# Pacing of the embedding-row gathers issued from the GpSimd queue

A Trainium2 kernel in raw Bass, reviewed for correctness before it was run.

## The reference

~~~python
import numpy as np
import jax
import jax.numpy as jnp
def _softmax(x, axis=-1):
    return jax.nn.softmax(x, axis=axis)
def _gelu(x):
    return jax.nn.gelu(x, approximate=True)
def _silu(x):
    return jax.nn.silu(x)
def _sigmoid(x):
    return jax.nn.sigmoid(x)
def _layernorm(x, axis=-1, eps=1e-05):
    m = jnp.mean(x, axis=axis, keepdims=True)
    v = jnp.var(x, axis=axis, keepdims=True)
    return (x - m) / jnp.sqrt(v + eps)
def _scatter_add(tgt, idx, src, axis=0):
    return tgt.at[idx].add(src)
def _segment_sum(src, seg, n):
    return jax.ops.segment_sum(src, seg, n)
kernel_name = 'mk_dlrm_tower_d1_rec_r8_cc8c44'
def setup_inputs(seed: int=0):
    np.random.seed(seed)
    _w = jnp.asarray
    def _rec_inputs():
        import jax
        import jax.numpy as jnp
        _tk = jax.random.key(seed)
        dense_ctx = jax.random.normal(jax.random.fold_in(_tk, 190), (512, 16), jnp.float32)
        ids = jnp.stack([jax.random.randint(jax.random.fold_in(_tk, 200 + f), (512,), 0, v, jnp.int32) for f, v in enumerate([125000, 12500, 12500, 1250, 1000, 1250, 1000, 1000, 1000, 1250, 1250, 1000, 1000, 1250, 1250, 1000, 1250, 12500, 1250, 1250, 1000, 1000, 1250, 12500, 12500, 12500, 12500])], axis=1)
        tbl_0 = 0.05 * jax.random.normal(jax.random.fold_in(_tk, 500 + 0), (125000, 128), jnp.float32)
        tbl_1 = 0.05 * jax.random.normal(jax.random.fold_in(_tk, 500 + 1), (12500, 128), jnp.float32)
        tbl_2 = 0.05 * jax.random.normal(jax.random.fold_in(_tk, 500 + 2), (12500, 128), jnp.float32)
        tbl_3 = 0.05 * jax.random.normal(jax.random.fold_in(_tk, 500 + 3), (1250, 128), jnp.float32)
        tbl_4 = 0.05 * jax.random.normal(jax.random.fold_in(_tk, 500 + 4), (1000, 128), jnp.float32)
        tbl_5 = 0.05 * jax.random.normal(jax.random.fold_in(_tk, 500 + 5), (1250, 128), jnp.float32)
        tbl_6 = 0.05 * jax.random.normal(jax.random.fold_in(_tk, 500 + 6), (1000, 128), jnp.float32)
        tbl_7 = 0.05 * jax.random.normal(jax.random.fold_in(_tk, 500 + 7), (1000, 128), jnp.float32)
        tbl_8 = 0.05 * jax.random.normal(jax.random.fold_in(_tk, 500 + 8), (1000, 128), jnp.float32)
        tbl_9 = 0.05 * jax.random.normal(jax.random.fold_in(_tk, 500 + 9), (1250, 128), jnp.float32)
        tbl_10 = 0.05 * jax.random.normal(jax.random.fold_in(_tk, 500 + 10), (1250, 128), jnp.float32)
        tbl_11 = 0.05 * jax.random.normal(jax.random.fold_in(_tk, 500 + 11), (1000, 128), jnp.float32)
        tbl_12 = 0.05 * jax.random.normal(jax.random.fold_in(_tk, 500 + 12), (1000, 128), jnp.float32)
        tbl_13 = 0.05 * jax.random.normal(jax.random.fold_in(_tk, 500 + 13), (1250, 128), jnp.float32)
        tbl_14 = 0.05 * jax.random.normal(jax.random.fold_in(_tk, 500 + 14), (1250, 128), jnp.float32)
        tbl_15 = 0.05 * jax.random.normal(jax.random.fold_in(_tk, 500 + 15), (1000, 128), jnp.float32)
        tbl_16 = 0.05 * jax.random.normal(jax.random.fold_in(_tk, 500 + 16), (1250, 128), jnp.float32)
        tbl_17 = 0.05 * jax.random.normal(jax.random.fold_in(_tk, 500 + 17), (12500, 128), jnp.float32)
        tbl_18 = 0.05 * jax.random.normal(jax.random.fold_in(_tk, 500 + 18), (1250, 128), jnp.float32)
        tbl_19 = 0.05 * jax.random.normal(jax.random.fold_in(_tk, 500 + 19), (1250, 128), jnp.float32)
        tbl_20 = 0.05 * jax.random.normal(jax.random.fold_in(_tk, 500 + 20), (1000, 128), jnp.float32)
        tbl_21 = 0.05 * jax.random.normal(jax.random.fold_in(_tk, 500 + 21), (1000, 128), jnp.float32)
        tbl_22 = 0.05 * jax.random.normal(jax.random.fold_in(_tk, 500 + 22), (1250, 128), jnp.float32)
        tbl_23 = 0.05 * jax.random.normal(jax.random.fold_in(_tk, 500 + 23), (12500, 128), jnp.float32)
        tbl_24 = 0.05 * jax.random.normal(jax.random.fold_in(_tk, 500 + 24), (12500, 128), jnp.float32)
        tbl_25 = 0.05 * jax.random.normal(jax.random.fold_in(_tk, 500 + 25), (12500, 128), jnp.float32)
        tbl_26 = 0.05 * jax.random.normal(jax.random.fold_in(_tk, 500 + 26), (12500, 128), jnp.float32)
        _rk = jax.random.fold_in(_tk, 7)
        W_top1 = 0.0521996 * jax.random.normal(jax.random.fold_in(_tk, 801), (367, 512), jnp.float32)
        W_top2 = 0.0441942 * jax.random.normal(jax.random.fold_in(_tk, 802), (512, 256), jnp.float32)
        W_top3 = 0.0625 * jax.random.normal(jax.random.fold_in(_tk, 803), (256, 1), jnp.float32)
        b_top1 = jnp.zeros((512,), jnp.float32)
        b_top2 = jnp.zeros((256,), jnp.float32)
        return (dense_ctx, ids, tbl_0, tbl_1, tbl_2, tbl_3, tbl_4, tbl_5, tbl_6, tbl_7, tbl_8, tbl_9, tbl_10, tbl_11, tbl_12, tbl_13, tbl_14, tbl_15, tbl_16, tbl_17, tbl_18, tbl_19, tbl_20, tbl_21, tbl_22, tbl_23, tbl_24, tbl_25, tbl_26, W_top1, b_top1, W_top2, b_top2, W_top3)
    dense_ctx, ids, tbl_0, tbl_1, tbl_2, tbl_3, tbl_4, tbl_5, tbl_6, tbl_7, tbl_8, tbl_9, tbl_10, tbl_11, tbl_12, tbl_13, tbl_14, tbl_15, tbl_16, tbl_17, tbl_18, tbl_19, tbl_20, tbl_21, tbl_22, tbl_23, tbl_24, tbl_25, tbl_26, W_top1, b_top1, W_top2, b_top2, W_top3 = _rec_inputs()
    def _L0_rec_setup():
        import jax, jax.numpy as jnp
        import numpy as np
        def _tri_indices(num_feas):
            return np.array([i * num_feas + j for j in range(1, num_feas) for i in range(j)], dtype=np.int32)
        key = jax.random.key(seed)
        batch, num_feas, embed_dim = (2048, 27, 128)
        inputs = jax.random.normal(key, (batch, num_feas, embed_dim), dtype=jnp.float32)
        return {'inputs': inputs, 'num_feas': num_feas}
    _L0_rec_all = _L0_rec_setup()
    _L0_rec_in = {k: v for k, v in _L0_rec_all.items() if k in ()}
    del _L0_rec_all
    return {'dense_ctx': dense_ctx, 'ids': ids, 'tbl_0': tbl_0, 'tbl_1': tbl_1, 'tbl_2': tbl_2, 'tbl_3': tbl_3, 'tbl_4': tbl_4, 'tbl_5': tbl_5, 'tbl_6': tbl_6, 'tbl_7': tbl_7, 'tbl_8': tbl_8, 'tbl_9': tbl_9, 'tbl_10': tbl_10, 'tbl_11': tbl_11, 'tbl_12': tbl_12, 'tbl_13': tbl_13, 'tbl_14': tbl_14, 'tbl_15': tbl_15, 'tbl_16': tbl_16, 'tbl_17': tbl_17, 'tbl_18': tbl_18, 'tbl_19': tbl_19, 'tbl_20': tbl_20, 'tbl_21': tbl_21, 'tbl_22': tbl_22, 'tbl_23': tbl_23, 'tbl_24': tbl_24, 'tbl_25': tbl_25, 'tbl_26': tbl_26, 'W_top1': W_top1, 'b_top1': b_top1, 'W_top2': W_top2, 'b_top2': b_top2, 'W_top3': W_top3}
def reference(dense_ctx, ids, tbl_0, tbl_1, tbl_2, tbl_3, tbl_4, tbl_5, tbl_6, tbl_7, tbl_8, tbl_9, tbl_10, tbl_11, tbl_12, tbl_13, tbl_14, tbl_15, tbl_16, tbl_17, tbl_18, tbl_19, tbl_20, tbl_21, tbl_22, tbl_23, tbl_24, tbl_25, tbl_26, W_top1, b_top1, W_top2, b_top2, W_top3):
    import jax
    import jax.numpy as jnp
    def _L0_rec_ref(inputs, num_feas):
        import jax, jax.numpy as jnp
        import numpy as np
        def _tri_indices(num_feas):
            return np.array([i * num_feas + j for j in range(1, num_feas) for i in range(j)], dtype=np.int32)
        dot = jnp.einsum('bnd,bmd->bnm', inputs, inputs)
        idx = jnp.asarray(_tri_indices(num_feas))
        flat = dot.reshape(inputs.shape[0], num_feas * num_feas)
        return flat[:, idx]
    e = jnp.stack([tbl_0[ids[:, 0]], tbl_1[ids[:, 1]], tbl_2[ids[:, 2]], tbl_3[ids[:, 3]], tbl_4[ids[:, 4]], tbl_5[ids[:, 5]], tbl_6[ids[:, 6]], tbl_7[ids[:, 7]], tbl_8[ids[:, 8]], tbl_9[ids[:, 9]], tbl_10[ids[:, 10]], tbl_11[ids[:, 11]], tbl_12[ids[:, 12]], tbl_13[ids[:, 13]], tbl_14[ids[:, 14]], tbl_15[ids[:, 15]], tbl_16[ids[:, 16]], tbl_17[ids[:, 17]], tbl_18[ids[:, 18]], tbl_19[ids[:, 19]], tbl_20[ids[:, 20]], tbl_21[ids[:, 21]], tbl_22[ids[:, 22]], tbl_23[ids[:, 23]], tbl_24[ids[:, 24]], tbl_25[ids[:, 25]], tbl_26[ids[:, 26]]], axis=1)
    z = _L0_rec_ref(e, 27)
    z = z.reshape(z.shape[0], -1)
    h = jnp.concatenate([z, dense_ctx], axis=1)
    h = jnp.maximum(h @ W_top1 + b_top1, 0.0)
    h = jnp.maximum(h @ W_top2 + b_top2, 0.0)
    y = h @ W_top3
    return y
_drawn_inputs = setup_inputs
def setup_inputs(seed=0):
    import zlib
    import numpy as np
    out = dict(_drawn_inputs(seed))
    spreads = {'b_top1': (0.0, 0.1), 'b_top2': (0.0, 0.1)}
    factors = {}
    for name, (base, spread) in spreads.items():
        noise = np.random.default_rng([zlib.crc32(name.encode()), seed]).standard_normal(out[name].shape)
        drawn = base * np.exp(spread * noise) if base else spread * noise
        out[name] = jnp.asarray(drawn.astype(out[name].dtype))
    for name, factor in factors.items():
        out[name] = (out[name] * factor).astype(out[name].dtype)
    return out
~~~

## The kernel before

This version passed the check below.

~~~python
from contextlib import ExitStack
import numpy as np
import concourse.bass as bass
from concourse import mybir
F32 = mybir.dt.float32
F32R = mybir.dt.float32r
I32 = mybir.dt.int32
ALU = mybir.AluOpType
ACT = mybir.ActivationFunctionType
P = 128
QUAD = 32
QUADS = P // QUAD
LOOKED_UP_TABLES = [4, 6, 3, 7, 8, 5, 11, 12, 9, 15, 20, 10, 21]
PLACES = [f for f in range(27) if f not in LOOKED_UP_TABLES] + LOOKED_UP_TABLES
LOOKED_UP = [*range(27 - len(LOOKED_UP_TABLES), 27)]
ROWS_K = 125
def runs(features):
    out = []
    for n, f in enumerate(features):
        if out and out[-1][1] + out[-1][2] == f:
            out[-1][2] += 1
        else:
            out.append([n, f, 1])
    return out
SLOTS = 7
MOVED_SLOTS = 3
K_SLOTS = SLOTS - MOVED_SLOTS
SHORT = QUADS * MOVED_SLOTS - 2
GAP = QUAD - SHORT
def laid_w1(W1, pair_rows):
    n_out, CTX_ROWS = W1.shape[1], (W1.shape[0] - len(pair_rows)) // 2
    laid = np.zeros((P, K_SLOTS, n_out), W1.dtype)
    row = 0
    for j in range(1, len(PLACES)):
        a, q = divmod(j + 1, QUADS)
        at = QUAD * q + (GAP if a < MOVED_SLOTS else 0)
        laid[at:at + j, a if a < MOVED_SLOTS else a - MOVED_SLOTS] = W1[pair_rows[row:row + j]]
        row += j
    for q in range(2):
        laid[QUAD * q + GAP:QUAD * q + GAP + CTX_ROWS, 0] = W1[row:row + CTX_ROWS]
        row += CTX_ROWS
    return laid.reshape(P, -1)
def build_tower(nc, ids, ids_looked_up, dense_ctx_t, tables, W1, b1, W2, b2, W3, out):
    batch, FEATS = ids.shape
    D = tables[0].shape[1]
    TILES = batch // P
    CTX = dense_ctx_t.shape[0]
    H1, H2 = W2.shape
    H1C, H2C = H1 // P, H2 // P
    assert SLOTS == (FEATS - 1 + 1) // QUADS + 1
    UNMOVED = K_SLOTS - 1
    assert QUADS * 2 * MOVED_SLOTS - 2 <= GAP
    FIRST_SLOT = [1, 1, 0, 0]
    CTX_ROWS = CTX // 2
    assert CTX_ROWS <= SHORT
    gathered_features = [f for f in range(FEATS) if f not in LOOKED_UP]
    FGROUPS = [gathered_features[n:n + 4] for n in range(0, len(gathered_features), 4)]
    NFG = len(FGROUPS)
    def group(t, g):
        return FGROUPS[g]
    def rows_gathered(t, g):
        return 16 * sum(len(group(i, g)) for i in range(t + 1))
    NK = len(LOOKED_UP)
    assert NFG == 4
    CHS = [tables[f].shape[0] // ROWS_K for f in LOOKED_UP]
    SIZES = sorted(set(CHS))
    SPRAY = 120
    EMB_RING = 3
    AFTER_LOOKUPS = [0, 1, 2, 3, 5, 6, 7, 9, 10, 11, 13]
    AFTER_UNITS = [3, 5, 7, 8, 10]
    RING = 3
    EARLY = 2
    WARM = 5
    DVE_CHS = [ch - 1 for ch in CHS]
    SG = QUADS
    UNITG = 8
    UNITS = P // (SG * UNITG)
    WIDTH = SG * (FEATS - 1)
    ROWS = QUAD * (SG - 1) + FEATS - 1
    with ExitStack() as ctx:
        def sb(name, shape, dt=F32):
            return ctx.enter_context(nc.sbuf_tensor(name, shape, dt))
        def pb(name, shape):
            return ctx.enter_context(nc.psum_tensor(name, shape, F32))
        def sem(name):
            return ctx.enter_context(nc.semaphore(name))
        ids_sb = sb("ids_sb", [P, TILES, FEATS], I32)
        emb = sb("emb", [P, EMB_RING, sum(map(len, FGROUPS)), D])
        embT = sb("embT", [P, TILES, P, QUAD])
        table = sb("table", [P, RING, SIZES[-1], D])
        id_rows_r = sb("id_rows_r", [P, batch], F32R)
        pick = sb("pick", [P, NK, P], F32R)
        idrel = sb("idrel", [P, 2, batch])
        hi = sb("hi", [P, 2, SIZES[-1], D], F32R)
        lo = sb("lo", [P, 2, SIZES[-1], D], F32R)
        onehot = sb("onehot", [P, 2, SIZES[-1] * batch], F32R)
        base_i = sb("base_i", [P, 2], I32)
        base_f = sb("base_f", [P, 2])
        pairs = sb("pairs", [P, 2, SLOTS, P])
        w1_sb = sb("w1_sb", [P, K_SLOTS, H1])
        w2_sb = sb("w2_sb", [P, H1C, H2])
        w3_sb = sb("w3_sb", [P, H2C])
        b1_sb = sb("b1_sb", [P, H1C])
        b2_sb = sb("b2_sb", [P, H2C])
        h1T = sb("h1T", [P, 2, H1C, P])
        h2T = sb("h2T", [P, 2, H2C, P])
        y_sb = sb("y_sb", [P, TILES])
        ident = sb("ident", [P, P])
        blank = sb("blank", [P, P])
        warm = sb("warm", [P, 1])
        chunk = sb("chunk", [P, 2])
        near = sb("near", [P, batch])
        id_rows = near[:, :].bitcast(I32)
        tr_ps = pb("tr_ps", [P, 2, 4, P])
        gram_ps = pb("gram_ps", [P, 2, UNITG, P])
        acc = pb("acc", [P, 2, 4 * P])
        ids_loaded = sem("ids_loaded")
        first_part_loaded = sem("first_part_loaded")
        table_loaded = [sem(f"table_loaded{r}") for r in range(RING)]
        gathered = [sem(f"gathered{g}") for g in range(NFG)]
        pads_zeroed = sem("pads_zeroed")
        blank_ready = sem("blank_ready")
        ident_zero = sem("ident_zero")
        ident_ready = sem("ident_ready")
        base_i_ready = sem("base_i_ready")
        base_f_ready = sem("base_f_ready")
        idrel_ready = sem("idrel_ready")
        near_ready = sem("near_ready")
        chunk_ready = sem("chunk_ready")
        weights_loaded = sem("weights_loaded")
        w1_loaded = sem("w1_loaded")
        onehot_by_dve = sem("onehot_by_dve")
        onehot_by_act = sem("onehot_by_act")
        id_rows_loaded = sem("id_rows_loaded")
        id_rows_zeroed = sem("id_rows_zeroed")
        id_rows_ready = sem("id_rows_ready")
        pick_ready = sem("pick_ready")
        ids_spread = sem("ids_spread")
        hi_ready = sem("hi_ready")
        lo_ready = sem("lo_ready")
        looked_up = sem("looked_up")
        vectors_out = sem("vectors_out")
        transposed = sem("transposed")
        embT_by = [sem("embT_by_dve"), sem("embT_by_act")]
        gram_done = sem("gram_done")
        pairs_by_dve = sem("pairs_by_dve")
        pairs_by_act = sem("pairs_by_act")
        rows_moved = [sem("rows_moved0"), sem("rows_moved1")]
        pairs_zeroed = sem("pairs_zeroed")
        ctx_loaded = sem("ctx_loaded")
        h1_done = sem("h1_done")
        relu1_by_act = sem("relu1_by_act")
        relu1_by_dve = sem("relu1_by_dve")
        h2_done = sem("h2_done")
        relu2_by_act = sem("relu2_by_act")
        relu2_by_dve = sem("relu2_by_dve")
        y_done = sem("y_done")
        y_copied = sem("y_copied")
        stored = sem("stored")
        ORDER = [(t, g) for t in range(TILES) for g in range(NFG)]
        AT_LOOKUP = {2: ORDER[0], 3: ORDER[1], 4: ORDER[2], 5: ORDER[3], 7: ORDER[4], 8: ORDER[5], 9: ORDER[6], 11: ORDER[7], 12: ORDER[8]}
        def tr(t, groups):
            return [("transposes", t, g) for g in groups if (t, g) in ORDER[len(AT_LOOKUP):]]
        STEPS = tr(0, range(NFG)) + tr(1, range(NFG)) + [("gram", 0, n) for n in range(UNITS)]
        for t in range(1, TILES - 1):
            STEPS += [("gram", t, 0), ("gram", t, 1)] + tr(t + 1, [0]) + [("gram", t, 2), ("h1", t - 1, None)]
            STEPS += tr(t + 1, [1]) + [("h2", t - 1, None)]
            STEPS += [("gram half 0", t, 3)] + tr(t + 1, [2]) + [("y", t - 1, None)]
            STEPS += tr(t + 1, [3]) + [("gram half 1", t, 3)]
        t = TILES - 1
        STEPS += [("gram", t, u) for u in range(UNITS)]
        STEPS += [("h1", t - 1, None), ("h1 unmoved slot", t, None), ("h2", t - 1, None), ("h1", t, None),
                  ("y", t - 1, None), ("h2", t, None), ("y", t, None)]
        MOVES = QUADS
        def parts(k):
            return [slice(0, CHS[k] // 2), slice(CHS[k] // 2, CHS[k])] if k < EARLY else [slice(0, CHS[k])]
        def parts_to(k):
            return k + min(k, EARLY)
        def one_hot(k, c):
            return onehot[0:ROWS_K, k % 2, batch * c:batch * (c + 1)]
        def spread_ps(k):
            return gram_ps[:, k % 2, 0:4, :].rearrange("p u c -> p (u c)")[:, 0:batch]
        def own(k):
            n = SIZES.index(CHS[k])
            return slice(n, n + 1)
        def tr_index(t, g):
            return t * NFG + g
        LAST = TILES - 1
        def h1_ps(t, n):
            return acc[:, n // 2, P * (n % 2):P * (n % 2 + 1)] if t < LAST else gram_ps[:, n // 2, 4 * (n % 2), :]
        def h2_ps(t, m):
            return tr_ps[:, m, 0, :] if t == LAST - 1 else acc[:, m, 2 * P:3 * P]
        def y_ps(t):
            return acc[:, 0, 3 * P + t:3 * P + t + 1] if t < LAST - 1 else gram_ps[:, 0, 0, t:t + 1]
        def h1_read(t, n):
            return H1C * t + (n + 1 if t == LAST else 2 * (n // 2 + 1))
        block = ctx.enter_context(nc.Block())
        @block.sync
        def _(sp):
            def load_table(k):
                f, r = LOOKED_UP[k], k % RING
                if k >= RING:
                    sp.wait_ge(lo_ready, parts_to(k - RING + 1))
                src = tables[f].rearrange("(p c) d -> p c d", c=CHS[k])
                for n, c in enumerate(parts(k) if k == 0 else [slice(0, CHS[k])]):
                    landed = first_part_loaded if k == 0 and n == 0 else table_loaded[r]
                    sp.dma_start(table[0:SPRAY, r, c, :], src[0:SPRAY, c, :]).then_inc(landed, 16)
                    sp.dma_start(table[SPRAY:ROWS_K, r, c, :], src[SPRAY:, c, :]).then_inc(landed, 16)
            sp.dma_start(ids_sb[:, :, :], ids.rearrange("(p t) f -> p t f", t=TILES)).then_inc(ids_loaded, 16)
            for k in range(RING):
                load_table(k)
            def load_context(t):
                for q in range(2):
                    sp.dma_start(pairs[QUAD * q:QUAD * q + CTX_ROWS, t % 2, 0, :],
                                 dense_ctx_t[CTX_ROWS * q:CTX_ROWS * (q + 1), t, :]).then_inc(ctx_loaded, 16)
            sp.dma_start(b1_sb[:, :], b1).then_inc(weights_loaded, 16)
            sp.dma_start(b2_sb[:, :], b2).then_inc(weights_loaded, 16)
            sp.dma_start(w3_sb[:, :], W3).then_inc(weights_loaded, 16)
            for k in range(RING, NK):
                load_table(k)
            sp.dma_start(w1_sb[:, :, :], W1.rearrange("p (a n) -> p a n", a=K_SLOTS)).then_inc(w1_loaded, 16)
            sp.dma_start(w2_sb[:, :, :], W2.rearrange("(c k) n -> k c n", k=P)).then_inc(weights_loaded, 16)
            sp.wait_ge(pairs_zeroed, 1)
            load_context(0)
            load_context(1)
            for t in range(TILES):
                sp.wait_ge(pairs_by_dve, UNITS * (t + 1))
                sp.wait_ge(pairs_by_act, UNITS * (t + 1))
                sp.wait_ge(ctx_loaded, 16 * 2 * min(t + 2, TILES))
                for q in range(QUADS):
                    sp.dma_start(pairs[QUAD * q + GAP:QUAD * (q + 1), t % 2, MOVED_SLOTS:2 * MOVED_SLOTS, :],
                                 pairs[QUAD * q:QUAD * q + SHORT, t % 2, 0:MOVED_SLOTS, :]).then_inc(rows_moved[t % 2], 16)
                if t + 2 < TILES:
                    sp.wait_ge(rows_moved[t % 2], 16 * MOVES * (t // 2 + 1))
                    load_context(t + 2)
            sp.wait_ge(y_copied, 2)
            sp.dma_start(out.rearrange("(p t) o -> p (t o)", t=TILES), y_sb[:, :]).then_inc(stored, 16)
            sp.wait_ge(stored, 16)
        @block.gpsimd
        def _(pool):
            for n, ch in enumerate(SIZES):
                nc.gpsimd.iota(base_i[:, n:n + 1], pattern=[[0, 1]], base=0,
                               channel_multiplier=-ch).then_inc(base_i_ready, 1)
            nc.gpsimd.memset(ident[:, :], 0.0).then_inc(ident_zero, 1)
            pool.wait_ge(ident_zero, 1)
            nc.gpsimd.affine_select(out=ident[:, :], in_=ident[:, :], compare_op=ALU.not_equal, fill=1.0,
                                    base=0, pattern=[[-1, P]], channel_multiplier=1).then_inc(ident_ready, 1)
            nc.gpsimd.memset(embT[:, 0:TILES // 2, :, FEATS:QUAD], 0.0).then_inc(pads_zeroed, 1)
            pool.wait_ge(ids_loaded, 16)
            for t in range(TILES):
                for g in range(NFG):
                    if t > 0:
                        pool.wait_ge(gathered[g], rows_gathered(t - 1, g))
                    if t >= EMB_RING:
                        pool.wait_ge(transposed, tr_index(t - EMB_RING, g) + 1)
                    n = tr_index(t, g)
                    if 0 < n < len(AFTER_LOOKUPS):
                        pool.wait_ge(looked_up, AFTER_LOOKUPS[n])
                    elif n > 0:
                        pool.wait_ge(gram_done, AFTER_UNITS[n - len(AFTER_LOOKUPS)])
                    for f in group(t, g):
                        pool.indirect_dma_start(emb[:, t % EMB_RING, gathered_features.index(f), :], None, tables[f],
                                                bass.IndirectOffsetOnAxis(ids_sb[:, t, f:f + 1], 0),
                                                ).then_inc(gathered[g], 16)
        @block.tensor
        def _(pe):
            def transposes(t, g):
                n = tr_index(t, g)
                pe.wait_ge(gathered[g], rows_gathered(t, g))
                if n >= 2:
                    pe.wait_ge(embT_by[n % 2], n // 2)
                first = sum(map(len, FGROUPS[:g]))
                for k in range(len(group(t, g))):
                    last = nc.tensor.transpose(tr_ps[:, n % 2, k, :], emb[:, t % EMB_RING, first + k, :], ident[:, :])
                last.then_inc(transposed, 1)
            def spread_ids(k):
                if k >= 2:
                    pe.wait_ge(idrel_ready, k - 1)
                nc.tensor.matmul(spread_ps(k), pick[:, k, :], id_rows_r[:, :],
                                 start=True, stop=True).then_inc(ids_spread, 1)
            def look_up(k):
                b = k % 2
                if k >= 2:
                    pe.wait_ge(vectors_out, k - 1)
                for c in range(CHS[k]):
                    for n, part in enumerate(parts(k)):
                        if c == part.start:
                            pe.wait_ge(hi_ready, parts_to(k) + n + 1)
                    if c < DVE_CHS[k]:
                        pe.wait_ge(onehot_by_dve, sum(DVE_CHS[:k]) + c + 1)
                    else:
                        pe.wait_ge(onehot_by_act, k + 1)
                    nc.tensor.matmul(acc[:, b, 0:batch], hi[0:ROWS_K, b, c, :], one_hot(k, c),
                                     start=(c == 0), stop=False)
                for c in range(CHS[k]):
                    for n, part in enumerate(parts(k)):
                        if c == part.start:
                            pe.wait_ge(lo_ready, parts_to(k) + n + 1)
                    last = nc.tensor.matmul(acc[:, b, 0:batch], lo[0:ROWS_K, b, c, :], one_hot(k, c),
                                            start=False, stop=(c == CHS[k] - 1))
                last.then_inc(looked_up, 1)
            def gram(t, n, groups):
                if t == 0 and n == 0:
                    pe.wait_ge(vectors_out, NK)
                    pe.wait_ge(pads_zeroed, 2)
                if n == 0:
                    count = tr_index(t + 1, 0)
                    pe.wait_ge(embT_by[0], -(-count // 2))
                    pe.wait_ge(embT_by[1], count // 2)
                u = UNITS * t + n
                if u >= 2:
                    pe.wait_ge(pairs_by_dve, u - 1)
                    pe.wait_ge(pairs_by_act, u - 1)
                vectors = embT[:, t, :, :].rearrange("d p f -> d (p f)")
                for g in groups:
                    p0 = SG * (UNITG * n + g)
                    last = nc.tensor.matmul(gram_ps[0:ROWS, u % 2, g, 0:WIDTH], vectors[:, QUAD * p0:QUAD * p0 + ROWS],
                                            embT[:, t, p0:p0 + SG, 1:FEATS], start=True, stop=True)
                if g == UNITG - 1:
                    last.then_inc(gram_done, 1)
            def h1(t, slots):
                pe.wait_ge(pairs_by_dve, UNITS * (t + 1))
                pe.wait_ge(pairs_by_act, UNITS * (t + 1))
                pe.wait_ge(w1_loaded, 16)
                for n in range(H1C):
                    for a in slots:
                        if n == 0 and a == 0:
                            pe.wait_ge(rows_moved[t % 2], 16 * MOVES * (t // 2 + 1))
                        last = nc.tensor.matmul(h1_ps(t, n),
                                                w1_sb[:, a, P * n:P * (n + 1)], pairs[:, t % 2, a + MOVED_SLOTS, :],
                                                start=(a == UNMOVED), stop=(a == UNMOVED - 1))
                    if a == UNMOVED - 1:
                        last.then_inc(h1_done, 1)
            def h2(t):
                pe.wait_ge(weights_loaded, 16 * 4)
                if t == LAST:
                    pe.wait_ge(relu1_by_act, 2 * t)
                    pe.wait_ge(relu1_by_dve, 2 * t)
                if t < LAST - 1:
                    pe.wait_ge(relu1_by_act, 2 * t + 2)
                for m in range(H2C):
                    for c in range(H1C):
                        if m == 0:
                            pe.wait_ge(relu1_by_act if c < 2 else relu1_by_dve, 2 * t + c % 2 + 1)
                        last = nc.tensor.matmul(h2_ps(t, m), w2_sb[:, c, P * m:P * (m + 1)], h1T[:, t % 2, c, :],
                                                start=(c == 0), stop=(c == H1C - 1))
                    last.then_inc(h2_done, 1)
            def y(t):
                if t == LAST - 1:
                    pe.wait_ge(relu1_by_act, 2 * TILES)
                for m in range(H2C):
                    pe.wait_ge((relu2_by_act, relu2_by_dve)[m], t + 1)
                    last = nc.tensor.matmul(y_ps(t), h2T[:, t % 2, m, :], w3_sb[:, m:m + 1],
                                            start=(m == 0), stop=(m == H2C - 1))
                last.then_inc(y_done, 1)
            pe.wait_ge(blank_ready, 1)
            for _ in range(WARM):
                nc.tensor.matmul(tr_ps[:, 1, 0, :], blank[:, :], blank[:, :], start=True, stop=True)
            pe.wait_ge(ident_ready, 1)
            pe.wait_ge(pick_ready, 1)
            pe.wait_ge(id_rows_ready, 1)
            spread_ids(0)
            spread_ids(1)
            for k in range(NK):
                if k in AT_LOOKUP:
                    transposes(*AT_LOOKUP[k])
                look_up(k)
                if k + 2 < NK:
                    spread_ids(k + 2)
            for kind, t, arg in STEPS:
                if kind == "transposes":
                    transposes(t, arg)
                elif kind == "gram":
                    gram(t, arg, range(UNITG))
                elif kind == "gram half 0":
                    gram(t, arg, range(UNITG // 2))
                elif kind == "gram half 1":
                    gram(t, arg, range(UNITG // 2, UNITG))
                elif kind == "h1 unmoved slot":
                    h1(t, [UNMOVED])
                elif kind == "h1":
                    h1(t, range(UNMOVED) if t == LAST else [UNMOVED, *range(UNMOVED)])
                elif kind == "h2":
                    h2(t)
                elif kind == "y":
                    y(t)
        def move_pairs(copy, t, n, s):
            view = gram_ps[QUAD * s:QUAD * s + FEATS - 1, (UNITS * t + n) % 2, :, :]
            c0 = (P // SG) * s + UNITG * n
            for q in range(QUADS):
                a = FIRST_SLOT[q]
                col = (FEATS - 1) * s + QUADS * a + q - 2
                src = view[:, :, col:col + QUADS * (SLOTS - 1 - a) + 1:QUADS]
                last = copy(pairs[QUAD * q:QUAD * q + FEATS - 1, t % 2, a:SLOTS, c0:c0 + UNITG],
                            src.rearrange("r g a -> r a g"))
            return last
        def move_vectors(copy, t, g):
            for k, f, n in runs(group(t, g)):
                last = copy(embT[:, t, :, f:f + n],
                            tr_ps[:, tr_index(t, g) % 2, k:k + n, :].rearrange("d f p -> d p f"))
            return last
        @block.vector
        def _(dve):
            def transposes(t, g):
                if tr_index(t, g) % 2 == 0:
                    dve.wait_ge(transposed, tr_index(t, g) + 1)
                    move_vectors(nc.vector.tensor_copy, t, g).then_inc(embT_by[0], 1)
            nc.vector.memset(blank[:, :], 0.0).then_inc(blank_ready, 1)
            for n, ch in enumerate(SIZES):
                nc.vector.memset(chunk[:, n:n + 1], -float(ch - 1)).then_inc(chunk_ready, 1)
            nc.vector.memset(id_rows_r[:, :].bitcast(F32), 0.0).then_inc(id_rows_zeroed, 1)
            dve.wait_ge(base_i_ready, 2)
            nc.vector.tensor_copy(base_f[:, :], base_i[:, :]).then_inc(base_f_ready, 1)
            dve.wait_ge(ident_ready, 1)
            nc.vector.tensor_copy(pick[:, :, :], ident[:, 0:NK].unsqueeze(2).broadcast_to([P, NK, P])).then_inc(pick_ready, 1)
            dve.wait_ge(id_rows_loaded, 16)
            dve.wait_ge(id_rows_zeroed, 1)
            nc.vector.tensor_copy(id_rows_r[0:NK, :], id_rows[0:NK]).then_inc(id_rows_ready, 1)
            nc.vector.memset(pairs[:, :, 0, :], 0.0)
            nc.vector.memset(pairs[:, :, SLOTS - 1, :], 0.0).then_inc(pairs_zeroed, 1)
            nc.vector.memset(embT[:, TILES // 2:, :, FEATS:QUAD], 0.0).then_inc(pads_zeroed, 1)
            for k in range(NK):
                r, b = k % RING, k % 2
                dve.wait_ge(idrel_ready, k + 1)
                if k >= 2:
                    dve.wait_ge(looked_up, k - 1)
                for c in range(DVE_CHS[k]):
                    nc.vector.tensor_scalar(one_hot(k, c), idrel[0:ROWS_K, b, 0:batch], float(c), None,
                                            ALU.is_equal).then_inc(onehot_by_dve, 1)
                for n, c in enumerate(parts(k)):
                    dve.wait_ge(hi_ready, parts_to(k) + n + 1)
                    nc.vector.tensor_tensor(lo[0:ROWS_K, b, c, :], table[0:ROWS_K, r, c, :], hi[0:ROWS_K, b, c, :],
                                            ALU.subtract).then_inc(lo_ready, 1)
                if k - 1 in AT_LOOKUP:
                    transposes(*AT_LOOKUP[k - 1])
            if NK - 1 in AT_LOOKUP:
                transposes(*AT_LOOKUP[NK - 1])
            for kind, t, arg in STEPS:
                if kind == "transposes":
                    transposes(t, arg)
                elif kind in ("gram", "gram half 1"):
                    if t >= 2 and arg == 0:
                        dve.wait_ge(h1_done, H1C * (t - 1))
                    dve.wait_ge(gram_done, UNITS * t + arg + 1)
                    for s in (0, 1):
                        last = move_pairs(nc.vector.tensor_copy, t, arg, s)
                    last.then_inc(pairs_by_dve, 1)
                elif kind == "h1":
                    dve.wait_ge(weights_loaded, 16 * 4)
                    for n in (2, 3):
                        dve.wait_ge(h1_done, h1_read(t, n))
                        nc.vector.tensor_scalar(h1T[:, t % 2, n, :], h1_ps(t, n), b1_sb[:, n:n + 1], 0.0,
                                                ALU.add, ALU.max).then_inc(relu1_by_dve, 1)
                elif kind == "h2":
                    dve.wait_ge(h2_done, 2 * t + 2)
                    nc.vector.tensor_scalar(h2T[:, t % 2, 1, :], h2_ps(t, 1), b2_sb[:, 1:2], 0.0,
                                            ALU.add, ALU.max).then_inc(relu2_by_dve, 1)
            dve.wait_ge(y_done, TILES)
            nc.vector.tensor_copy(y_sb[:, LAST - 1:TILES], gram_ps[:, 0, 0, LAST - 1:TILES]).then_inc(y_copied, 1)
        @block.scalar
        def _(act):
            def transposes(t, g):
                if tr_index(t, g) % 2 == 1:
                    act.wait_ge(transposed, tr_index(t, g) + 1)
                    move_vectors(nc.scalar.copy, t, g).then_inc(embT_by[1], 1)
            def vectors(k):
                act.wait_ge(looked_up, k + 1)
                nc.scalar.copy(embT[:, :, :, LOOKED_UP[k]],
                               acc[:, k % 2, 0:batch].rearrange("d (t p) -> d t p", p=P)).then_inc(vectors_out, 1)
            act.dma_start(id_rows[0:NK], ids_looked_up).then_inc(id_rows_loaded, 16)
            act.wait_ge(chunk_ready, 2)
            nc.scalar.activation(warm[:, :], chunk[:, 0:1], ACT.Square)
            act.wait_ge(base_f_ready, 1)
            for k in range(NK):
                r, b = k % RING, k % 2
                act.wait_ge(ids_spread, k + 1)
                if k >= 2:
                    act.wait_ge(looked_up, k - 1)
                nc.scalar.activation(idrel[0:ROWS_K, b, 0:batch], spread_ps(k)[0:ROWS_K, :],
                                     ACT.Identity, bias=base_f[0:ROWS_K, own(k)]).then_inc(idrel_ready, 1)
                for n, c in enumerate(parts(k)):
                    if k == 0 and n == 0:
                        act.wait_ge(first_part_loaded, 16 * 2)
                    else:
                        act.wait_ge(table_loaded[r], 16 * 2 * (k // RING + 1))
                    nc.scalar.copy(hi[0:ROWS_K, b, c, :], table[0:ROWS_K, r, c, :]).then_inc(hi_ready, 1)
                act.wait_ge(idrel_ready, k + 1)
                nc.scalar.activation(near[0:ROWS_K, 0:batch], idrel[0:ROWS_K, b, 0:batch], ACT.Square,
                                     bias=chunk[0:ROWS_K, own(k)]).then_inc(near_ready, 1)
                act.wait_ge(near_ready, k + 1)
                nc.scalar.activation(one_hot(k, CHS[k] - 1), near[0:ROWS_K, 0:batch], ACT.Relu,
                                     bias=1.0, scale=-1.0).then_inc(onehot_by_act, 1)
                if k >= 1:
                    vectors(k - 1)
                if k - 1 in AT_LOOKUP:
                    transposes(*AT_LOOKUP[k - 1])
            if NK - 1 in AT_LOOKUP:
                transposes(*AT_LOOKUP[NK - 1])
            vectors(NK - 1)
            for kind, t, arg in STEPS:
                if kind == "transposes":
                    transposes(t, arg)
                elif kind in ("gram", "gram half 1"):
                    if t >= 2 and arg == 0:
                        act.wait_ge(h1_done, H1C * (t - 1))
                    act.wait_ge(gram_done, UNITS * t + arg + 1)
                    for s in (2, 3):
                        last = move_pairs(nc.scalar.copy, t, arg, s)
                    last.then_inc(pairs_by_act, 1)
                elif kind == "h1":
                    act.wait_ge(weights_loaded, 16 * 4)
                    for n in (0, 1):
                        act.wait_ge(h1_done, h1_read(t, n))
                        nc.scalar.activation(h1T[:, t % 2, n, :], h1_ps(t, n), ACT.Relu,
                                             bias=b1_sb[:, n:n + 1]).then_inc(relu1_by_act, 1)
                elif kind == "h2":
                    act.wait_ge(h2_done, 2 * t + 1)
                    nc.scalar.activation(h2T[:, t % 2, 0, :], h2_ps(t, 0), ACT.Relu,
                                         bias=b2_sb[:, 0:1]).then_inc(relu2_by_act, 1)
            act.wait_ge(y_done, LAST - 1)
            nc.scalar.copy(y_sb[:, 0:LAST - 1], acc[:, 0, 3 * P:3 * P + LAST - 1]).then_inc(y_copied, 1)
def kernel(**inputs):
    import numpy as np
    import concourse.bacc as bacc
    from concourse.bass_utils import run_bass_kernel_spmd
    ids, ctx = inputs["ids"][:, PLACES], inputs["dense_ctx"]
    tiles = ids.shape[0] // P
    by_group = ids.reshape(QUADS, P // QUADS, tiles, -1).transpose(1, 0, 2, 3).reshape(P, tiles, -1)
    places = [(PLACES[i], PLACES[j]) for j in range(len(PLACES)) for i in range(j)]
    pair_rows = [max(ij) * (max(ij) - 1) // 2 + min(ij) for ij in places]
    laid = {
        "ids": by_group.reshape(ids.shape),
        "ids_looked_up": by_group[:, :, LOOKED_UP].transpose(2, 1, 0).reshape(-1, ids.shape[0]),
        "ctx_t": ctx.reshape(P, tiles, -1).transpose(2, 1, 0),
        "W1": laid_w1(inputs["W_top1"], pair_rows),
        "b1": inputs["b_top1"].reshape(-1, P).T,
        "W2": inputs["W_top2"],
        "b2": inputs["b_top2"].reshape(-1, P).T,
        "W3": inputs["W_top3"].reshape(-1, P).T,
    }
    feats = ids.shape[1]
    for f in range(feats):
        laid[f"tbl_{f}"] = inputs[f"tbl_{PLACES[f]}"]
    nc = bacc.Bacc("TRN2", target_bir_lowering=False, num_devices=1)
    arrays, aps = {}, {}
    for name, a in laid.items():
        a = np.ascontiguousarray(a)
        arrays[f"in_{name}"] = a
        aps[name] = nc.dram_tensor(f"in_{name}", a.shape, mybir.dt.from_np(a.dtype), kind="ExternalInput").ap()
    out = nc.dram_tensor("out_y", (ids.shape[0], 1), F32, kind="ExternalOutput").ap()
    build_tower(nc, aps["ids"], aps["ids_looked_up"], aps["ctx_t"], [aps[f"tbl_{f}"] for f in range(feats)],
                aps["W1"], aps["b1"], aps["W2"], aps["b2"], aps["W3"], out)
    r = run_bass_kernel_spmd(nc, [arrays], core_ids=[0])
    return r.results[0]["out_y"]
~~~

## The change

The embedding rows of the 14 gathered features are fetched by indirect DMA in groups of four (the last of two), tile by tile, into a three-tile ring `emb`. Until now each group was held back by hand-tuned points in the TensorE program, listed in `AFTER_LOOKUPS` and `AFTER_UNITS`. The new version drops both lists and lets the gathers pace themselves: a group is issued once the rows of the group before it have landed. The rows should then be ready well before their transposes, with only one group in flight at a time.

~~~diff
--- before.py
+++ after.py
@@ -65,10 +65,8 @@
     CHS = [tables[f].shape[0] // ROWS_K for f in LOOKED_UP]
     SIZES = sorted(set(CHS))
     SPRAY = 120
     EMB_RING = 3
-    AFTER_LOOKUPS = [0, 1, 2, 3, 5, 6, 7, 9, 10, 11, 13]
-    AFTER_UNITS = [3, 5, 7, 8, 10]
     RING = 3
     EARLY = 2
     WARM = 5
     DVE_CHS = [ch - 1 for ch in CHS]
@@ -252,13 +250,11 @@
                     if t > 0:
                         pool.wait_ge(gathered[g], rows_gathered(t - 1, g))
                     if t >= EMB_RING:
                         pool.wait_ge(transposed, tr_index(t - EMB_RING, g) + 1)
-                    n = tr_index(t, g)
-                    if 0 < n < len(AFTER_LOOKUPS):
-                        pool.wait_ge(looked_up, AFTER_LOOKUPS[n])
-                    elif n > 0:
-                        pool.wait_ge(gram_done, AFTER_UNITS[n - len(AFTER_LOOKUPS)])
+                    if tr_index(t, g) > 0:
+                        before = ORDER[tr_index(t, g) - 1]
+                        pool.wait_ge(gathered[before[1]], rows_gathered(*before))
                     for f in group(t, g):
                         pool.indirect_dma_start(emb[:, t % EMB_RING, gathered_features.index(f), :], None, tables[f],
                                                 bass.IndirectOffsetOnAxis(ids_sb[:, t, f:f + 1], 0),
                                                 ).then_inc(gathered[g], 16)
~~~

## The check

The check is the build for the chip, then a run in the instruction-level simulator with its race detector on. The run must end, and the outputs must be finite and agree with the reference within bounds. The ways it can end:

A. it passes
B. a data race: two accesses to the same memory (SBUF, PSUM or DRAM) that nothing orders, a PSUM bank conflict among them
C. a semaphore race: a wait that different increments can meet, or an increment or clear that is not ordered with a wait and can change what the wait sees
D. deadlock or hang: instructions wait on each other for ever, whether the build finds the cycle, the simulator stops, or the run times out
E. NaN or inf turns up in an output or on the way
F. wrong values: finite, but they differ from the reference by more than the check allows
G. a read of memory that was never written or still holds another tile's data, or an access out of bounds
H. the build refuses the kernel: no space, an operand or instruction that the hardware rules do not allow, or a check of the builder such as low-precision accumulation
I. the chip stops the program with an error

## The review, before the run

**What the removed waits protected.** The riskiest possibility is that `looked_up` and `gram_done` ordered some memory access as well as setting the pace. After the `embT` pad memset, GpSimd only gathers. It reads `ids_sb`, which is loaded once and covered by `pool.wait_ge(ids_loaded, 16)`. It reads the DRAM tables, which nothing writes, and it writes `emb`. So only `emb` needs examination.

**`emb` reuse.** There are 4 tiles and `EMB_RING = 3`, so tiles 0, 1 and 2 go to fresh slots. Running ahead there overwrites nothing. Tile 3 returns to slot 0 and keeps `pool.wait_ge(transposed, tr_index(t - EMB_RING, g) + 1)`, that is 1, 2, 3, 4 for g = 0..3.

Only TensorE increments `transposed`, once per group and in `ORDER`. A count of g+1 therefore means the last transpose of (0, g) has finished reading. The earlier gather's write is ordered by the kept wait on `gathered[g]`. The slices `gathered_features.index(f)` are disjoint between groups.

**Counts on `gathered`.** Group sizes are 4, 4, 4, 2. `rows_gathered` is 64, 128, 192, 256 for g = 0..2 and 32, 64, 96, 128 for g = 3.
- The new wait for (t, g>0) is on `gathered[g-1]` at `rows_gathered(t, g-1)`. For (t, 0) it is on `gathered[3]` at `rows_gathered(t-1, 3)`.
- Each threshold equals exactly what has already been issued on that semaphore, so it is reachable and demands every increment.

**Semaphore ambiguity.** This is the place that deserves the least trust. GpSimd may now issue (1, 0) before TensorE has executed its tile-0 wait `gathered[0] >= 64`.

The Trainium skill's "DMA: Bandwidth & Descriptors" warns that two DMAs sharing a semaphore can meet a wait with the wrong completions. Here (1, 0) is issued only after GpSimd itself has seen 64, so none of its increments can help to reach 64. The four DMAs inside a group share a semaphore, but every wait asks for their full sum.

The earlier version already allowed this overlap once. Gather (3, 1) needed `gram_done >= 7`, while TensorE's wait for (2, 1) comes after the seventh unit and after `("h1", 0, None)`. That version passed, so a late wait on a monotone count is accepted when, as here, GpSimd itself has waited for that count before it issues more.

**Deadlock.** The new waits depend only on DMAs already issued from the same queue. The only remaining dependence on TensorE is `transposed` for tile 3. It needs transposes (0, 0..3) at lookups 2 to 5, whose gathers were issued long before. Transposes wait on `gathered` and `embT_by`, neither of which depends on a later gather. Removing the waits on `looked_up` and `gram_done` takes edges out of the graph, and the edges added point backwards in the queue.

**Outstanding work.** At most one group, four indirect DMAs, is in flight. Descriptor pressure does not rise above the size of one group.

**Build.** `ORDER`, `tr_index` and `rows_gathered` are all defined before the GpSimd block runs. `rows_gathered(*before)` unpacks (t, g) correctly. For n = 0 the guard skips `ORDER[-1]`. No use of `AFTER_LOOKUPS` or `AFTER_UNITS` remains. Shapes and allocations are unchanged.

**TensorE consumer.** `transposes` still waits on `gathered[g]` at `rows_gathered(t, g)` before it reads `emb`, so early or late gathers give the same bytes. The `tr_ps` alternation with `embT_by` is untouched.

**PSUM.** No PSUM access is added, and the TensorE, VectorE and ScalarE programs are unchanged. Their semaphore orderings on `gram_ps`, `acc` and `tr_ps` do not pass through GpSimd; the pad memset that is signalled by `pads_zeroed` still precedes the gathers.

**Numerics and uninitialised reads.** No arithmetic changes. Every `emb` slice that is transposed has been gathered first.

The remaining effect is on timing: earlier gathers share the 16 DMA engines with the table loads, and those are semaphore-guarded.

Chances: A 94%, B 1.5%, C 2%, D 1%, E 0.2%, F 0.4%, G 0.3%, H 0.4%, I 0.2%.

Forecast: A.

## The result

The version passed the check. It also gave the right result on a Trainium2 chip.

## An earlier try

An earlier version of this change failed with a semaphore race:

~~~text
SemaphoreRace: Pool (I-157) waits for semaphore $105 gathered0 >= 16, which can be met by Pool (I-151) (incremented it to 16) and also by Pool (I-154) (incremented it to 32): on hardware the wait may pass after either.
~~~

From that version to this one:

~~~diff
--- before.py
+++ after.py
@@ -245,18 +245,16 @@
                                     base=0, pattern=[[-1, P]], channel_multiplier=1).then_inc(ident_ready, 1)
             nc.gpsimd.memset(embT[:, 0:TILES // 2, :, FEATS:QUAD], 0.0).then_inc(pads_zeroed, 1)
             pool.wait_ge(ids_loaded, 16)
-            issued = []
             for t in range(TILES):
                 for g in range(NFG):
                     if t > 0:
                         pool.wait_ge(gathered[g], rows_gathered(t - 1, g))
                     if t >= EMB_RING:
                         pool.wait_ge(transposed, tr_index(t - EMB_RING, g) + 1)
+                    if tr_index(t, g) > 0:
+                        before = ORDER[tr_index(t, g) - 1]
+                        pool.wait_ge(gathered[before[1]], rows_gathered(*before))
                     for f in group(t, g):
-                        issued.append(g)
-                        if len(issued) > 2:
-                            before = issued[:-2]
-                            pool.wait_ge(gathered[before[-1]], 16 * before.count(before[-1]))
                         pool.indirect_dma_start(emb[:, t % EMB_RING, gathered_features.index(f), :], None, tables[f],
                                                 bass.IndirectOffsetOnAxis(ids_sb[:, t, f:f + 1], 0),
                                                 ).then_inc(gathered[g], 16)
~~~

## Which parts matter

Each of these was run through the same check:

- the change without its part at lines 69 to 70 (from `AFTER_LOOKUPS = [0, 1, 2, 3, 5, 6, 7, 9, 10, 11, 13]`) of the kernel before: passed the check

## Why

After its opening setup GpSimd does nothing but gather rows into `emb`, so the things to check are `emb`, the counts on `gathered[g]` and progress.

**Ring reuse.** There are four tiles and `EMB_RING = 3`, so only tile 3 writes over rows used before, in slot 0. Its order against the readers is the kept line `pool.wait_ge(transposed, tr_index(t - EMB_RING, g) + 1)`, with thresholds 1, 2, 3, 4. TensorE raises `transposed` once per group, on the last transpose, in `ORDER`.

In the version before, the waits for tile 3 on `gram_done >= 5, 7, 8, 10` implied the same order, because TensorE runs the transposes of tile 0 before any gram step. Now this line carries the order alone. Without it, a gather of tile 3 would be unordered against the transposes of tile 0 (not run).

**Counts on `gathered`.** The groups hold 4, 4, 4 and 2 features, so a group adds 64 or 32. The new wait `pool.wait_ge(gathered[before[1]], rows_gathered(*before))` asks for everything issued on that semaphore so far. For (0, 1) that is `gathered[0] >= 64`, after four gathers of 16. No three of the four reach 64.

The earlier try shows the slip that breaks this. It let two gathers stay in flight and waited for all older ones. At the third gather of (0, 0), `before` was `[0]`, so the wait was `gathered[0] >= 16`. Two gathers had by then been issued on that semaphore, and either could supply the 16. The tool said the wait "can be met by Pool (I-151) (incremented it to 16) and also by Pool (I-154) (incremented it to 32)". The fix waits only at group boundaries, for the full sum.

**TensorE's late waits.** Gathers may now run ahead, so `pe.wait_ge(gathered[g], rows_gathered(t, g))` can execute after increments of the next tile have begun. It still means the right thing. The next gather on `gathered[g]` is issued only after GpSimd has seen that same threshold, so the increments of the next tile cannot help to reach it. The line under `if t > 0:` states this directly, and the new wait implies it as well. The passing run confirms that the detector accepts it.

**Progress.** Each new wait names gathers already issued earlier in the same queue. The only wait on TensorE left in the gather loop is `transposed` for tile 3, and the only gathers it needs are those of tile 0. No cycle can form.

**The lists.** Keeping the `AFTER_LOOKUPS` and `AFTER_UNITS` definitions also passed. Nothing reads them after the change, so removing them is only tidying.

**Not settled.** No run leaves out the new wait itself. By reading, the `t > 0` wait alone would keep every count unambiguous, with up to 14 gathers in flight, but that is not run. No times are shown, so whether the new pacing is faster or slower is open.

## On a chip

This version also gave the right result on a Trainium2 chip, so correctness there does not rest on the simulator alone. The Trainium skill's "Debugging Trainium Hangs" lists too many descriptors on the Pool queue as a cause of hangs, and nothing shown says whether the simulator models that limit. By the code, at most one group of four gathers is outstanding; how the earlier gathers share the DMA engines with the table loads is not shown by any timing.

## The review in hindsight

The forecast was right. The deciding step was the one under "Semaphore ambiguity": "(1, 0) is issued only after GpSimd itself has seen 64, so none of its increments can help to reach 64", together with "every wait asks for their full sum". That is exactly the property the earlier try lacked with its wait for 16.

The supporting precedent holds on a recount. The review says the earlier version "already allowed this overlap once" and cites gather (3, 1): it needed `gram_done >= 7`, met by the third unit of tile 1, while TensorE reaches its wait for (2, 1) after that unit. Gather (3, 0) does not repeat it, because (2, 0) is `ORDER[8]`, which TensorE transposes at lookup 12, before any gram step.

The review found the `transposed` wait to be sufficient, but did not say that the removed `gram_done` waits had implied the same order and that the line now stands alone.

## What to carry to other kernels

When several DMAs share a semaphore, check whether each wait asks for the sum of everything that can have been issued on it by then, or for less. Unless the producer had waited for that same count before it issued the rest, a wait for part of the sum can be met by the wrong DMA, and the earlier try was refused for exactly that. When hand-set pacing waits are removed, list what they ordered by implication, and find the line that orders each reuse of a buffer without them. Where a consumer waits late on a rising count that DMAs raise, check that the producer had waited for that same count before issuing more on it, and check separately what keeps the buffer from being overwritten before the read.
